# A change to a kernel

A Trainium2 kernel in raw Bass. Each change is traced through the code before it is run; then its result is given, and at the end why.

## The inputs

From the reference program:

~~~python
kernel_name = 'mk_decoder_preln_d2_seqx_r4_00a3cb'
~~~

The reference program's inputs, by name, type and shape:

~~~text
x: float32 [4, 512, 256]
ctx_1024: float32 [4, 1024, 256]
L0_attn_Wq: float32 [256, 256]
L0_attn_bq: float32 [256]
L0_attn_Wk: float32 [256, 256]
L0_attn_bk: float32 [256]
L0_attn_Wv: float32 [256, 256]
L0_attn_bv: float32 [256]
L0_xattn_gamma_media: float32 [256]
L0_xattn_beta_media: float32 [256]
L0_xattn_gamma_lat: float32 [256]
L0_xattn_beta_lat: float32 [256]
L0_xattn_Wq: float32 [256, 1024]
L0_xattn_bq: float32 [1024]
L0_xattn_Wkv: float32 [256, 2048]
L0_xattn_bkv: float32 [2048]
L0_xattn_Wo: float32 [1024, 256]
L0_xattn_bo: float32 [256]
L0_ffn_w1: float32 [1024, 256]
L0_ffn_conv_w: float32 [1024, 1, 3]
L0_ffn_conv_b: float32 [1024]
L0_ffn_w2: float32 [256, 1024]
L1_attn_Wq: float32 [256, 256]
L1_attn_bq: float32 [256]
L1_attn_Wk: float32 [256, 256]
L1_attn_bk: float32 [256]
L1_attn_Wv: float32 [256, 256]
L1_attn_bv: float32 [256]
L1_attn_Wo: float32 [256, 256]
L1_attn_bo: float32 [256]
L1_xattn_Wq: float32 [256, 256]
L1_xattn_bq: float32 [256]
L1_xattn_Wk: float32 [256, 256]
L1_xattn_bk: float32 [256]
L1_xattn_Wv: float32 [256, 256]
L1_xattn_bv: float32 [256]
L1_xattn_Wo: float32 [256, 256]
L1_xattn_bo: float32 [256]
L1_ffn_Wg: float32 [256, 8]
L1_ffn_bg: float32 [8]
L1_ffn_W1: float32 [8, 256, 256]
L1_ffn_b1: float32 [8, 256]
L1_ffn_W2: float32 [8, 256, 256]
L1_ffn_b2: float32 [8, 256]
~~~

## The kernel

This version passes the check below. Parts that the changes do not touch are left out, as marked.

~~~python
import concourse.bass as bass
import numpy as np
from concourse import mybir
from contextlib import ExitStack
F32 = mybir.dt.float32
F16 = mybir.dt.float16
ALU = mybir.AluOpType
ACT = mybir.ActivationFunctionType
AX = mybir.AxisListType
B, S, D = 4, 512, 256
NCTX = 1024
P = 128
NT = S // P
DC = D // P
HID = 1024
NM = HID // P
XH, XD = 8, 128
XIN = XH * XD
NKV = NCTX + S
KT_TILES = NKV // P
LH, LD = 16, 16
KR = 96
NE = 8
OWN_PER_BATCH = 187
BL = 64
ROUND = 1.5 * 2.0 ** 23
RESIDENT = [("aq", DC, D), ("ak", DC, D), ("av", DC, D), ("xq", DC, XIN), ("xkv", DC, 2 * XIN),
# ... lines 28 to 34 left out
NW = _n
WCH = 8
assert NW % WCH == 0
WC = NW // WCH
EW = 2 * DC * D
# ... lines 40 to 46 left out
NCOL = _n
# ... lines 48 to 51 left out
NROW = _n
class Signal:
    def __init__(self, nc, ctx, name, per_batch=0, credit=0):
        self.sem = ctx.enter_context(nc.semaphore(name))
        self.per_batch, self.credit = per_batch, credit
    def at(self, b, n):
        return b * self.per_batch + n + self.credit
class Order:
    def __init__(self, eng, sem):
        self.eng, self.sem, self.n, self.base, self.open = eng, sem, 0, 0, []
    def mark(self, ins):
        self.n += 1
        ins.then_inc(self.sem, 1)
    def wait(self, lag=0):
        self.eng.wait_ge(self.sem, self.base + self.n - lag)
    def link(self, ins):
        self.mark(ins)
        self.wait()
    def enter(self, i, first, per_turn):
        self.open.append((self.n, self.base, per_turn))
        self.base = self.base + (i - first) * per_turn
    def leave(self, turns):
        n, base, per_turn = self.open.pop()
        assert self.n - n == per_turn, (self.n - n, per_turn)
        self.n, self.base = n + per_turn * turns, base
def decoder(nc, x_dram, ctx_dram, ctxT_dram, w_dram, moe_in, tern_in, col_in, row_in, b2_in, mask_in,
            rope_q_in, rope_k_in, ident_in, ident16_in, out):
    c_ = ExitStack()
    with c_:
        def sb(name, shape, dt=F32):
            return c_.enter_context(nc.sbuf_tensor(name, shape, dt))
        def sig(name, per_batch=0, credit=0):
            return Signal(nc, c_, name, per_batch, credit)
# ... lines 85 to 114 left out
        ARENA = 97 * 1024
        arena = sb("arena", [P, ARENA // 4])
        class Layout:
            def __init__(self, at=0):
                self.at = at
            def take(self, shape, dt=F32):
                n = int(np.prod(shape)) * (4 if dt == F32 else 2)
                assert n % 4 == 0 and self.at + n <= ARENA, (self.at, n)
                v = arena[:, self.at // 4:(self.at + n) // 4]
                self.at += n
                if dt != F32:
                    v = v.bitcast(dt)
                names = "abcd"[:len(shape)]
                if len(shape) > 1:
                    v = v.rearrange("p (" + " ".join(names) + ") -> p " + " ".join(names),
                                    **{k: s for k, s in zip(names, shape)})
                return v
            def pair(self, shape):
                return self.take(shape, F16), self.take(shape, F16)
# ... lines 134 to 158 left out
        on = lay.take([NT, P])
# ... lines 160 to 168 left out
        qs = lay.take([LH, S], F16)
        ks = lay.take([LH, NCTX], F16)
        VW = 2 * LD + 2
# ... lines 172 to 179 left out
        dq = lay.pair([DC, S])
        dk = lay.pair([DC, NCTX])
        rt = lay.take([2, 2, S])
# ... lines 183 to 189 left out
        ps = c_.enter_context(nc.psum_tensor("ps", [P, 8, 512], F32))
        def banks(k, n):
            return ps[:, k:k + n, :].rearrange("p k n -> p (k n)")
        ew_d = nc.dram_tensor("ew_d", (2, P, NE * EW), F16, kind="Internal").ap()
        qd = nc.dram_tensor("qd", (2, D, S), F16, kind="Internal").ap()
        kd = nc.dram_tensor("kd", (2, D, NCTX), F16, kind="Internal").ap()
        const_in, pads_set = sig("const_in"), sig("pads_set")
        w_in = [sig(f"w_in{i}") for i in range(2)]
        w_hi, w_lo = sig("w_hi"), sig("w_lo", 0, 1)
        ew_out = [sig(f"ew_out{i}", 0, 1) for i in range(2)]
        t_in, t_sum, t_all, t_done = sig("t_in"), sig("t_sum"), sig("t_all"), sig("t_done")
        y_in = sig("y_in", 16)
        x_in, ctx_in_s, craw_in, ew_in = (sig("x_in", 16), sig("ctx_in", 16), sig("craw_in", 16),
                                          sig("ew_in", 32))
        x_out = sig("x_out", 16, 1)
        k_out, q_out, qk_in = sig("k_out", 6 * 16), sig("q_out", 4 * 16), sig("qk_in", 15 * 16)
        var_ready, rstd_ready = sig("var_ready", 9), sig("rstd_ready", 9)
        y_ready, y_t, y_hi, y_lo = sig("y_ready", 10), sig("y_t", 20, 1), sig("y_hi", 20), sig("y_lo", 20)
        aff_done = sig("aff_done", 6)
        a_proj, a_q, a_hi, a_lo = sig("a_proj", 7), sig("a_q", 2), sig("a_hi", 7), sig("a_lo", 7)
        a_scores, a_max, a_exp = sig("a_scores", 1), sig("a_max", 1), sig("a_exp", 1)
        a_pt, a_pthi, a_ptlo, a_out = sig("a_pt", 1), sig("a_pthi", 1), sig("a_ptlo", 1), sig("a_out", 1)
        NU = 8 * XH
        NTI = NT * XH
        u_mm, u_hi, u_lo, u_q = sig("u_mm", NU), sig("u_hi", NU), sig("u_lo", NU, 1), sig("u_q", XH)
        s_mm, s_max, s_exp = sig("s_mm", NTI), sig("s_max", NTI), sig("s_exp", NTI)
        pt_mm, pt_hi, pt_lo = sig("pt_mm", 3 * NTI), sig("pt_hi", 3 * NTI), sig("pt_lo", 3 * NTI)
        o_mm, o_done = sig("o_mm", NTI), sig("o_done", NTI, 1)
# ... lines 218 to 222 left out
        lq_mm, lq_q, lq_hi, lq_lo = sig("lq_mm", 4), sig("lq_q", 2), sig("lq_hi", 4), sig("lq_lo", 4)
        rows_zero = sig("rows_zero", 2)
        cr_hi, cr_lo = sig("cr_hi", DC), sig("cr_lo", DC)
        rp_mm, rp_mul, rp_sum, rp_hi, rp_lo = sig("rp_mm", 6), sig("rp_mul", 6), sig("rp_sum", 6), sig("rp_hi", 6), sig("rp_lo", 6, 1)
        lv_mm, lv_hi, lv_lo = sig("lv_mm", 6), sig("lv_hi", 6), sig("lv_lo", 6)
        ones_set = sig("ones_set", 1)
        UD, UE = 32, 64
        UN = UD + UE
        ls_mm, ls_max, ls_exp = sig("ls_mm", UN), sig("ls_max", UN), sig("ls_exp", UN)
# ... lines 232 to 240 left out
        def W(name, c, n0, n):
            width = next(w_ for k_, _, w_ in RESIDENT if k_ == name)
            at = OFF[name] + c * width + n0
            return wh[:, bass.ds(at, n)], wl[:, bass.ds(at, n)]
        def C(name, i=0):
            return col[:, bass.ds(COL[name] + i, 1)]
        def R(name, n=D):
            return row[:, ROW[name]:ROW[name] + n]
        def both(pair, *at):
            return tuple(t[at] for t in pair)
        def rows4(v_, n=NT):
            return v_.unsqueeze(1).to_broadcast([P, n, v_.shape[-1]])
        def alone(eng):
            eng.sem_inc(passed.sem, 1)
        CTX_AT = (7, 0)
        FIRST = (0, 1, 4, 5, 2, 3, 6)
        CTX_DST = [both(cT, slice(None), slice(None), slice(512 * k, 512 * k + 512)) for k in range(3)]
        FIRST_BANK = (6, 5, 4, 3, 7, 2, 6)
        VALUE_BANK = (2, 3, 0, 1)
        XS = float(np.float32(XD ** -0.5))
        MODES = [dict(nk=S, heads=2, bodies=8, first=0, body0=0), dict(nk=NCTX, heads=1, bodies=16, first=UD, body0=8)]
        block = c_.enter_context(nc.Block())
        @block.sync
        def _(sp):
# ... lines 265 to 268 left out
            for dst, src in consts:
                sp.dma_start(dst[:], src).then_inc(const_in.sem, 16)
            for k in range(2):
                sp.dma_start(tstage[k], tern_in[k]).then_inc(t_in.sem, 16)
# ... lines 273 to 277 left out
            with sp.Fori(0, 2) as it:
# ... lines 279 to 283 left out
                for s_ in range(2):
                    sp.wait_ge(w_lo.sem, w_lo.at(0, WCH + 2 * it + s_ + 1))
                    alone(sp)
                    for part in range(2):
                        sp.dma_start(ew_d[part, :, bass.ds(it * 4 * EW + s_ * 2 * EW, 2 * EW)],
                                     est[s_][part]).then_inc(ew_out[s_].sem, 16)
            sp.wait_ge(w_lo.sem, w_lo.at(0, WCH + 4))
            for s_ in range(2):
                sp.wait_ge(ew_out[s_].sem, ew_out[s_].at(0, 64))
            sp.wait_ge(t_done.sem, 2)
            with sp.Fori(0, B) as b:
                sp.wait_ge(x_out.sem, x_out.at(b, 0))
                alone(sp)
                sp.dma_start(x[:], x_dram[bass.ds(b, 1)].rearrange("b (i p) d -> p (b i) d", p=P)).then_inc(x_in.sem, 16)
                sp.wait_ge(e_added.sem, e_added.at(b, 0))
                alone(sp)
                sp.dma_start(ctx_tok, ctx_dram[bass.ds(b, 1)].rearrange("b (i p) d -> p (b i) d", p=P)).then_inc(ctx_in_s.sem, 16)
                sp.wait_ge(xo_added.sem, xo_added.at(b, 1))
                alone(sp)
                sp.dma_start(craw, ctxT_dram[bass.ds(b, 1)].rearrange("b (c p) t -> p (b c) t", p=P)).then_inc(craw_in.sem, 16)
                def send(split, d_, src, n, c0, c1, done):
                    sp.wait_ge(split[0].sem, split[0].at(b, split[1]))
                    alone(sp)
                    for part in range(2):
                        sp.dma_start(d_[part, P * c0:P * c1, 0:n].rearrange("(c p) t -> p c t", p=P),
                                     src[part][:, c0:c1, 0:n]).then_inc(done.sem, 16)
                def stack(sent, count, d_, heads, n, c0, c1):
                    sp.wait_ge(sent.sem, sent.at(b, 16 * count))
                    alone(sp)
                    sp.wait_ge(rows_zero.sem, rows_zero.at(b, 2))
                    alone(sp)
                    for r_, part in enumerate((0, 1, 0) if d_ is qd else (0, 0, 1)):
                        sp.dma_start(heads[16 * r_:16 * r_ + 16, P // LD * c0:P // LD * c1, 0:n],
                                     d_[part, P * c0:P * c1, 0:n].rearrange("(h d) t -> d h t", d=LD))\
                          .then_inc(qk_in.sem, 16)
                send((lq_lo, 2), kd, dk, S, 0, 2, k_out)
                send((lq_lo, 4), qd, dq, S, 0, 2, q_out)
                stack(k_out, 2, kd, ks, S, 0, 2)
                stack(q_out, 2, qd, qs, S, 0, 2)
                for c in range(DC):
                    send((rp_lo, 2 * c + 2), kd, dk, NCTX, c, c + 1, k_out)
                    sp.wait_ge(ls_mm.sem, ls_mm.at(b, UD))
                    alone(sp)
                    stack(k_out, 4 + 2 * c, kd, ks, NCTX, c, c + 1)
                send((rp_lo, 6), qd, dq, S, 0, 2, q_out)
                stack(q_out, 4, qd, qs, S, 0, 2)
                sp.wait_ge(ls_mm.sem, ls_mm.at(b, UN))
                for part in range(2):
                    sp.dma_start(ew[:, part, :], ew_d[part]).then_inc(ew_in.sem, 16)
                sp.wait_ge(e_added.sem, e_added.at(b, NE))
                alone(sp)
                sp.dma_start(out[bass.ds(b, 1)].rearrange("b (i p) d -> p (b i) d", p=P), x[:]).then_inc(x_out.sem, 16)
            sp.wait_ge(x_out.sem, x_out.at(B, 0))
        @block.gpsimd
        def _(pool):
            def zero_rows(t):
                nc.gpsimd.memset(t[0:KR].rearrange("p h t -> p (h t)").bitcast(F32), 0.0).then_inc(rows_zero.sem, 1)
            nc.gpsimd.memset(ones[:], 1.0).then_inc(pads_set.sem, 1)
# ... lines 342 to 345 left out
            def add_rotated(b, j):
                pool.wait_ge(rp_mul.sem, rp_mul.at(b, j + 1))
                nc.gpsimd.tensor_tensor(rt[:, j % 2, 0, :], rt[:, j % 2, 0, :], rt[:, j % 2, 1, :], ALU.add)\
                  .then_inc(rp_sum.sem, 1)
# ... lines 350 to 369 left out
        def _(pe):
            mm = nc.tensor.matmul
            pe.sem_inc(y_t.sem, 1)
            def product(out_, pairs):
                last, n = None, len(pairs)
                for k, ((lh, ll), (rh, rl_)) in enumerate(pairs):
                    mm(out_, lh, rh, start=(k == 0), stop=False)
                    mm(out_, lh, rl_, start=False, stop=False)
                    last = mm(out_, ll, rh, start=False, stop=(k == n - 1))
                return last
            def keep_warm(n, bank):
                for _ in range(n):
                    mm(ps[:, bank, :], ident16[:], wh[:, 0:512], start=True, stop=True)
            def transpose_y(b, k, at=(0, 1)):
                pe.wait_ge(y_ready.sem, y_ready.at(b, k + 1))
                for c in range(DC):
                    for i in range(NT):
                        last = nc.tensor.transpose(ps[:, at[c], P * i:P * i + P], y[:, i, P * c:P * c + P], ident[:])
                    last.then_inc(y_t.sem, 1)
# ... lines 389 to 444 left out
            def scores(b, par, i):
                for t in range(3):
                    last = product(ps[:, t, :], [(both(qT[par], slice(None), slice(P * i, P * i + P)),
                                                  both(kT[par], slice(None), slice(512 * t, 512 * t + 512)))])
                last.then_inc(s_mm.sem, 1)
            def project(tiles, heads):
                for i in tiles:
                    for h in heads:
                        (oh, ol), (wh_, wl_) = both(oT, slice(None), h, slice(P * i, P * i + P)), W("xo", h, 0, D)
                        d_ = ps[:, i, 0:D]
                        mm(d_, oh, wh_, start=(h == 0), stop=False)
                        mm(d_, oh, wl_, start=False, stop=False)
                        last = mm(d_, ol, wh_, start=False, stop=(h == XH - 1))
                return last
# ... lines 459 to 516 left out
            def bitnet(b):
                transpose_y(b, 4)
                pe.wait_ge(y_lo.sem, y_lo.at(b, 10))
                def early_transposes(m):
                    pe.wait_ge(h_silu.sem, h_silu.at(b, m + 1))
                    for i in range(2):
                        last = nc.tensor.transpose(ps[:, 4 + 2 * i + m // 4, P * (m % 4):P * (m % 4) + P],
                                                   g[:, m, P * i:P * i + P], ident[:])
                        if m == NM - 1:
                            last.then_inc(g_t.sem, 1)
# ... lines 527 to 544 left out
                for j in range(NT + 1):
# ... lines 546 to 553 left out
                    if j >= 1:
# ... lines 555 to 561 left out
                        last.then_inc(f_mm.sem, 1)
            def unit_scores(b, mode, it, k, ahead=0):
                kk = k + ahead
                it, kk = it + kk // 4, kk % 4
                u = mode["first"] + it * 4 + kk
                if not (isinstance(it, int) and it == 0 and kk < 2):
                    pe.wait_ge(ls_exp.sem, ls_exp.at(b, u - 1))
                for t in range(2):
                    if mode["heads"] == 2:
                        h, i, k0 = 2 * it + kk // 2, 2 * (kk % 2) + t, 0
                    else:
                        h, i, k0 = it, kk, 512 * t
                    last = mm(ps[:, 2 * (kk % 2) + t, :], qs[0:KR, bass.ds(h, 1), P * i:P * i + P].rearrange("p a n -> p (a n)"),
                              ks[0:KR, bass.ds(h, 1), k0:k0 + 512].rearrange("p a n -> p (a n)"), start=True, stop=True)
                last.then_inc(ls_mm.sem, 1)
            def unit_transpose(b, mode, it, k, ahead=0):
                kk = k + ahead
                it, kk = it + kk // 4, kk % 4
                u = mode["first"] + it * 4 + kk
                pe.wait_ge(ls_exp.sem, ls_exp.at(b, u + 1))
                for g_ in range(2):
                    if not (isinstance(it, int) and it + kk == 0):
                        pe.wait_ge(lt_lo.sem, lt_lo.at(b, 2 * u - 1 + g_))
                    for t in range(4):
                        n = 4 * g_ + t
                        last = nc.tensor.transpose(ps[:, 4 + g_, P * t:P * t + P], lp[:, kk % 2, P * n:P * n + P], ident[:])
                    last.then_inc(lt_mm.sem, 1)
            def unit_out(b, mode, it, k):
                u = mode["first"] + it * 4 + k
                pe.wait_ge(lt_lo.sem, lt_lo.at(b, 2 * (u + 1)))
                if k == 0:
                    pe.wait_ge(lo_done.sem, lo_done.at(b, mode["body0"] + it))
                two = mode["heads"] == 2
                nkt = mode["nk"] // P
                for t in range(2 if two else 1):
                    i = 2 * (k % 2) + t if two else k
                    h = 2 * it + k // 2 if two else it
                    o0 = (i * 2 + k // 2) * VW if two else i * VW
                    for kt in range(nkt):
                        n = t * nkt + kt
                        hi, lo = (part[:, n, :] for part in lpT[k % 2])
                        mm(ps[:, 6, o0:o0 + VW - 1], hi,
                           v16[:, kt, bass.ds(h, 1), 0:VW - 1].rearrange("p a n -> p (a n)"), start=(kt == 0), stop=False)
                        last = mm(ps[:, 6, o0:o0 + 1 + LD], lo,
                                  v16[:, kt, bass.ds(h, 1), 0:1 + LD].rearrange("p a n -> p (a n)"), start=False, stop=(kt == nkt - 1))
                last.then_inc(lo_mm.sem, 1)
            def attend(b, m_):
                mode = MODES[m_]
                pe.wait_ge(lv_lo.sem, lv_lo.at(b, (2, 6)[m_]))
                pe.wait_ge(qk_in.sem, qk_in.at(b, (96, 240)[m_]))
                for u in range(3):
                    unit_scores(b, mode, 0, u)
                nb = mode["bodies"]
                unit_transpose(b, mode, 0, 0)
                unit_scores(b, mode, 0, 3)
                with pe.Fori(0, nb - 1) as it:
                    for k in range(4):
                        unit_transpose(b, mode, it, k, 1)
                        unit_scores(b, mode, it, k, 4)
                        unit_out(b, mode, it, k)
                for k in range(4):
                    if k < 3:
                        unit_transpose(b, mode, nb - 1, k, 1)
                    unit_out(b, mode, nb - 1, k)
                if m_ == 0:
                    pe.wait_ge(cr_lo.sem, cr_lo.at(b, DC))
                    rope_product(b, 0)
                else:
                    keep_warm(12, 0)
                transpose_y(b, 6 + 2 * m_)
                if m_ == 0:
                    rope_product(b, 1)
                pe.wait_ge(y_lo.sem, y_lo.at(b, 2 * (7 + 2 * m_)))
                for i in range(NT):
                    last = product(ps[:, 2 + i // 2, D * (i % 2):D * (i % 2) + D],
                                   [(both(yT, slice(None), c, slice(P * i, P * i + P)), W(("so", "co")[m_], c, 0, D))
                                    for c in range(DC)])
                last.then_inc(lx_mm.sem, 1)
            def self_attention(b):
                pe.wait_ge(var_ready.sem, var_ready.at(b, 7))
                keep_warm(8, 4)
                transpose_y(b, 5)
                pe.wait_ge(y_lo.sem, y_lo.at(b, 12))
                for j, (name, m) in enumerate([("sk", 0), ("sk", 1), ("sq", 0), ("sq", 1)]):
                    product(ps[:, 2 + j, :], [(W(name, c, P * m, P), both(yT, slice(None), c)) for c in range(DC)])\
                        .then_inc(lq_mm.sem, 1)
                for i in range(NT):
                    last = product(ps[:, 6 + i // 2, D * (i % 2):D * (i % 2) + D],
                                   [(both(yT, slice(None), c, slice(P * i, P * i + P)), W("sv", c, 0, D)) for c in range(DC)])
                    if i % 2:
                        last.then_inc(lv_mm.sem, 1)
                attend(b, 0)
            def rope_product(b, j):
                if j >= 2:
                    pe.wait_ge(rp_mul.sem, rp_mul.at(b, j - 1))
                m = j - 4 if j >= 4 else j // 2
                t0 = 512 * (j % 2)
                src = [both(yT, slice(None), c) if j >= 4 else both(crT, slice(None), c, slice(t0, t0 + 512)) for c in range(DC)]
                for s_, name in enumerate((("cq", "cqs") if j >= 4 else ("ck", "cks"))):
                    last = product(ps[:, 4 + 2 * (j % 2) + s_, :], [(W(name, c, P * m, P), src[c]) for c in range(DC)])
                last.then_inc(rp_mm.sem, 1)
# ... lines 663 to 676 left out
            def expert_hidden(b, e, par):
                for m in range(DC):
                    last = product(ps[:, 2 * par + m, :],
                                   [(tuple(ew[:, part, bass.ds(e * EW + D * c + P * m, P)] for part in range(2)),
                                     both(yT, slice(None), c)) for c in range(DC)])
                    last.then_inc(e_h.sem, 1)
            def expert_out(b, e, par):
                pe.wait_ge(e_split.sem, e_split.at(b, e + 1))
                for i in range(NT):
                    last = product(ps[:, 4 + 2 * par + i // 2, D * (i % 2):D * (i % 2) + D],
                                   [(both(hgT[par], slice(None), c, slice(P * i, P * i + P)),
                                     tuple(ew[:, part, bass.ds(e * EW + DC * D + D * c, D)] for part in range(2)))
                                    for c in range(DC)])
                last.then_inc(e_y.sem, 1)
# ... lines 691 to 727 left out
        def _(act):
            A = nc.scalar.activation
            act.sem_inc(lo_done.sem, 1)
            with act.Fori(0, WCH // 2) as it:
                for s_ in range(2):
                    act.wait_ge(w_in[s_].sem, 16 * it + 16)
                    A(wh[:, bass.ds((2 * it + s_) * WC, WC)], stage[:, s_, 0:WC], ACT.Copy).then_inc(w_hi.sem, 1)
            with act.Fori(0, 2) as it:
                for s_ in range(2):
                    act.wait_ge(w_in[s_].sem, 16 * (WCH // 2) + 16 * it + 16)
                    act.wait_ge(ew_out[s_].sem, ew_out[s_].at(0, 32 * it))
                    A(est[s_][0], stage[:, s_, :], ACT.Copy).then_inc(w_hi.sem, 1)
            act.wait_ge(const_in.sem, 16 * 8)
            A(b2h[:], b2[:], ACT.Copy).then_inc(w_hi.sem, 1)
            def load_table(slot, func):
                A(warm[:, slot:slot + 1], col[:, 0:1], func)
            def split_hi(b, k, dst, bias=None, aff_k=None):
                for c in range(DC):
                    if aff_k is not None:
                        act.wait_ge(aff_done.sem, aff_done.at(b, 2 * aff_k + c + 1))
                        A(dst[0][:, c, :], aff[:, c, :], ACT.Copy).then_inc(y_hi.sem, 1)
                        continue
                    act.wait_ge(y_t.sem, y_t.at(b, 2 * k + c + 1))
                    if bias:
                        A(dst[0][:, c, :], ps[:, c, :], ACT.Identity, bias=C(bias, c)).then_inc(y_hi.sem, 1)
                    else:
                        A(dst[0][:, c, :], ps[:, c, :], ACT.Copy).then_inc(y_hi.sem, 1)
# ... lines 755 to 777 left out
            def unit_hi(b, h, par, k, n, bank=7):
# ... lines 779 to 789 left out
                else:
                    A(oT[0][:, bass.ds(h, 1), :].rearrange("p a n -> p (a n)"), ps[:, bank, :], ACT.Identity,
                      bias=C("xbv", h)).then_inc(u_hi.sem, 1)
            def exps(b, n, i):
                act.wait_ge(s_max.sem, s_max.at(b, n + 1))
                A(xp, banks(0, 3), ACT.Exp, bias=nm[:, i:i + 1], accum_out=sums[:, i:i + 1]).then_inc(s_exp.sem, 1)
            def head(b, h, par, last_head):
                for i in range(NT):
# ... lines 798 to 823 left out
            def bitnet(b):
                load_table(1, ACT.Silu)
                split_hi(b, 4, yT)
                def silu(m):
                    act.wait_ge(h_conv.sem, h_conv.at(b, m + 1))
                    A(g[:, m, :], conv[:, m % 2, 2, :], ACT.Silu).then_inc(h_silu.sem, 1)
                for m in range(NM):
                    act.wait_ge(h_mm.sem, h_mm.at(b, m + 1))
                    if m >= 3:
                        act.wait_ge(h_conv.sem, h_conv.at(b, m - 2))
                    A(hp[:, m % 3, 1:1 + S], ps[:, 2 + m % 2, :], ACT.Copy, scale=mw[:, 0:1]).then_inc(h_pad.sem, 1)
                    if m >= 2:
                        silu(m - 2)
                silu(NM - 2)
                silu(NM - 1)
                def scaled(i):
                    act.wait_ge(g_scale.sem, g_scale.at(b, i + 1))
                    A(gt[:, i % 2, :], banks(4 + 2 * (i % 2), 2), ACT.Identity, bias=C("round"),
                      scale=quant[:, 1, 2, i:i + 1]).then_inc(g_scaled.sem, 1)
# ... lines 843 to 850 left out
            def values_hi(b, n, t, bank):
                act.wait_ge(lv_mm.sem, lv_mm.at(b, n + 1))
                A(v16[:, 2 * t:2 * t + 2, :, 1:1 + LD], ps[:, bank, :].rearrange("p (t h d) -> p t h d", t=2, d=LD), ACT.Copy)\
                    .then_inc(lv_hi.sem, 1)
            def unit_exp(b, mode, it, k, ahead=0):
                kk = k + ahead
                it, kk = it + kk // 4, kk % 4
                u = mode["first"] + it * 4 + kk
                act.wait_ge(ls_max.sem, ls_max.at(b, u + 1))
                if mode["heads"] == 2:
                    for t in range(2):
                        last = A(lp[:, kk % 2, 512 * t:512 * t + 512], ps[:, 2 * (kk % 2) + t, :], ACT.Exp,
                                 bias=nm[:, 2 * kk + t:2 * kk + t + 1])
                else:
                    last = A(lp[:, kk % 2, :], banks(2 * (kk % 2), 2), ACT.Exp, bias=nm[:, 2 * kk:2 * kk + 1])
                last.then_inc(ls_exp.sem, 1)
            def unit_hi_l(b, mode, it, k, more):
                u = mode["first"] + it * 4 + k
                if more:
                    unit_exp(b, mode, it, k, 1)
                for g_ in range(2):
                    act.wait_ge(lt_mm.sem, lt_mm.at(b, 2 * u + g_ + 1))
                    A(lpT[k % 2][0][:, 4 * g_:4 * g_ + 4, :].rearrange("p a n -> p (a n)"), ps[:, 4 + g_, :], ACT.Copy)\
                        .then_inc(lt_hi.sem, 1)
            def body_out(b, mode, it):
                act.wait_ge(lo_mm.sem, lo_mm.at(b, mode["first"] + it * 4 + 4))
                alone(act)
                hb = mode["heads"]
                src = ps[:, 6, 0:NT * hb * VW].rearrange("p (t h n) -> p t h n", t=NT, h=hb)
                A(os_[:, :, bass.ds(it * hb, hb), 0:VW - 1], src[:, :, :, 0:VW - 1], ACT.Copy).then_inc(lo_done.sem, 1)
            def attend(b, m_):
                mode = MODES[m_]
                nb = mode["bodies"]
                unit_exp(b, mode, 0, 0)
                for k in range(4):
                    unit_hi_l(b, mode, 0, k, True)
                with act.Fori(1, nb - 1) as it:
                    for k in range(4):
                        unit_hi_l(b, mode, it, k, True)
                        if k == 0:
                            body_out(b, mode, it - 1)
                for k in range(4):
                    unit_hi_l(b, mode, nb - 1, k, k < 3)
                    if k == 0:
                        body_out(b, mode, nb - 2)
                body_out(b, mode, nb - 1)
                split_hi(b, 6 + 2 * m_, yT, bias=("sbv", "cbv")[m_])
                if m_ == 0:
                    for j in range(2):
                        rotated_hi(b, j)
            def rotated_hi(b, j):
                act.wait_ge(rp_sum.sem, rp_sum.at(b, j + 1))
                t0 = 512 * (j % 2)
                dst = dq[0][:, j - 4, :] if j >= 4 else dk[0][:, j // 2, t0:t0 + 512]
                A(dst, rt[:, j % 2, 0, :], ACT.Copy).then_inc(rp_hi.sem, 1)
            def self_attention(b):
                load_table(2, ACT.Exp)
                split_hi(b, 5, yT)
                for j in range(4):
                    if j < 2:
                        act.wait_ge(lq_mm.sem, lq_mm.at(b, j + 1))
                        A(dk[0][:, j, 0:S], ps[:, 2 + j, :], ACT.Identity, bias=C("sbk", j)).then_inc(lq_hi.sem, 1)
                    else:
                        act.wait_ge(lq_q.sem, lq_q.at(b, j - 1))
                        A(dq[0][:, j - 2, :], rt[:, 0, j - 2, :], ACT.Copy).then_inc(lq_hi.sem, 1)
                act.wait_ge(ones_set.sem, ones_set.at(b, 1))
                for t in range(2):
                    values_hi(b, t, t, 6 + t)
                act.wait_ge(craw_in.sem, craw_in.at(b, 16))
                for c in range(DC):
                    A(crT[0][:, c, :], craw[:, c, :], ACT.Copy).then_inc(cr_hi.sem, 1)
                attend(b, 0)
            def cross_attention(b):
                split_hi(b, 7, yT)
                for j in range(2, 6):
                    rotated_hi(b, j)
                for t in range(4):
                    values_hi(b, 2 + t, t, VALUE_BANK[t])
                attend(b, 1)
            def routed(b):
                load_table(3, ACT.Gelu)
                split_hi(b, 9, yT)
                act.wait_ge(r_oT.sem, r_oT.at(b, 1))
                A(mT[0:NE, :], ps[0:NE, 3, :], ACT.Copy).then_inc(r_mT.sem, 1)
                with act.Fori(0, NE // 2) as it:
                    for s_ in range(2):
                        act.wait_ge(e_split.sem, e_split.at(b, 2 * it))
                        for m in range(DC):
                            act.wait_ge(e_h.sem, e_h.at(b, 4 * it + 2 * s_ + m + 1))
                            alone(act)
                            A(hg[:, s_, m, :], ps[:, 2 * s_ + m, :], ACT.Gelu,
                              bias=C("b1", (2 * it + s_) * DC + m)).then_inc(e_gelu.sem, 1)
            with act.Fori(0, B) as b:
                windowed(b)
# ... lines 945 to 950 left out
        def _(dve):
            V = nc.vector
            own = Order(dve, dve_own.sem)
            TT, TS_, STT = V.tensor_tensor, V.tensor_scalar, V.scalar_tensor_tensor
            for signal in (w_lo, u_lo, o_done, e_added, e_split, rp_lo):
                dve.sem_inc(signal.sem, 1)
            for k in range(2):
                dve.wait_ge(t_in.sem, 32)
                V.tensor_reduce(wsum[:, k:k + 1], tstage[k], AX.X, ALU.add, apply_absolute_value=True).then_inc(t_sum.sem, 1)
            with dve.Fori(0, WCH // 2) as it:
                for s_ in range(2):
                    dve.wait_ge(w_hi.sem, 2 * it + s_ + 1)
                    at = bass.ds((2 * it + s_) * WC, WC)
                    TT(wl[:, at], stage[:, s_, 0:WC], wh[:, at], ALU.subtract).then_inc(w_lo.sem, 1)
            with dve.Fori(0, 2) as it:
                for s_ in range(2):
                    dve.wait_ge(w_hi.sem, WCH + 2 * it + s_ + 1)
                    TT(est[s_][1], stage[:, s_, :], est[s_][0], ALU.subtract).then_inc(w_lo.sem, 1)
            dve.wait_ge(t_all.sem, 1)
            own.link(TS_(mw[:], ps[:, 0, 0:2], 1.0 / (D * HID), 1e-5, ALU.mult, ALU.max))
            own.link(V.reciprocal(msc[:], mw[:]))
            for k in range(2):
                own.link(TS_(tstage[k], tstage[k], msc[:, k:k + 1], ROUND, ALU.mult, ALU.add))
                own.link(TS_(tstage[k], tstage[k], ROUND, -1.0, ALU.subtract, ALU.max))
                TS_(tern[:, k, :], tstage[k], 1.0, None, ALU.min).then_inc(t_done.sem, 1)
            dve.wait_ge(w_hi.sem, WCH + 5)
            own.link(TT(b2l[:], b2[:], b2h[:], ALU.subtract))
            dve.wait_ge(const_in.sem, 16 * 8)
            def moments(b, k, src):
                for i in range(NT):
                    own.mark(V.bn_stats(st[:, i, :], src[:, i, :]))
                own.wait()
                alone(dve)
                for i in range(NT):
                    own.mark(V.bn_aggr(mv[:, i, :], st[:, i, :]))
                own.wait()
                TS_(ve[:], mv[:, :, 1], 1e-5, None, ALU.add).then_inc(var_ready.sem, 1)
            def normalise(b, k, src, dst):
                dve.wait_ge(rstd_ready.sem, rstd_ready.at(b, k + 1))
                for i in range(NT):
                    last = TS_(dst[:, i, :], src[:, i, :], mv[:, i, 0:1], rstd[:, i:i + 1], ALU.subtract, ALU.mult)
                return last
            def norm(b, k, src, dst):
                moments(b, k, src)
                return normalise(b, k, src, dst)
            def affine(b, k, aff_k, at=(0, 1)):
                gn, bn = (("gm", "bm"), ("gm", "bm"), ("gl", "bl"))[aff_k]
                for c in range(DC):
                    dve.wait_ge(y_t.sem, y_t.at(b, 2 * k + c + 1))
                    TS_(aff[:, c, :], ps[:, at[c], :], C(gn, c), C(bn, c), ALU.mult, ALU.add).then_inc(aff_done.sem, 1)
            def split_lo(b, k, dst, bias=None, aff_k=None):
                for c in range(DC):
                    dve.wait_ge(y_hi.sem, y_hi.at(b, 2 * k + c + 1))
                    if aff_k is not None:
                        ins = TT(dst[1][:, c, :], aff[:, c, :], dst[0][:, c, :], ALU.subtract)
                    elif bias:
                        ins = STT(dst[1][:, c, :], ps[:, c, :], C(bias, c), dst[0][:, c, :], ALU.add, ALU.subtract)
                    else:
                        ins = TT(dst[1][:, c, :], ps[:, c, :], dst[0][:, c, :], ALU.subtract)
                    ins.then_inc(y_lo.sem, 1)
            def add_rows(bias):
                own.link(TT(x[:], x[:], rows4(R(bias)), ALU.add))
# ... lines 1013 to 1072 left out
            def maxes(b, n, i):
                dve.wait_ge(s_mm.sem, s_mm.at(b, n + 1))
                V.tensor_reduce(nm[:, i:i + 1], banks(0, 3), AX.X, ALU.max, negate=True).then_inc(s_max.sem, 1)
# ... lines 1076 to 1136 left out
            def bitnet(b):
# ... lines 1138 to 1151 left out
                def tap(m, k):
                    src, dst = hp[:, m % 3, k:k + S], conv[:, m % 2, k, :]
                    if k == 0:
                        dve.wait_ge(h_pad.sem, h_pad.at(b, m + 1))
                        own.mark(TS_(dst, src, C("cw", 3 * m), C("cb", m), ALU.mult, ALU.add))
                        return
                    ins = STT(dst, src, C("cw", 3 * m + k), conv[:, m % 2, k - 1, :], ALU.mult, ALU.add)
                    if k == 1:
                        own.mark(ins)
                    else:
                        ins.then_inc(h_conv.sem, 1)
# ... lines 1163 to 1175 left out
                def row_scales(i):
                    dve.wait_ge(g_t.sem, g_t.at(b, i + 1))
                    return scales(quant[:, 1, :, i:i + 1], banks(4 + 2 * (i % 2), 2).unsqueeze(1), mw[:, 1:2], g_scale)
                def quantise(i):
                    q = i % 2
                    dve.wait_ge(g_scaled.sem, g_scaled.at(b, i + 1))
                    own.mark(TS_(gt[:, q, :], gt[:, q, :], ROUND, -128.0, ALU.subtract, ALU.max))
                    if i >= 2:
                        dve.wait_ge(gq_t.sem, gq_t.at(b, i - 1))
                    own.wait()
                    TS_(gi[:, q, :], gt[:, q, :], 127.0, None, ALU.min).then_inc(g_quant.sem, 1)
                def add_tile(j, iv):
                    dve.wait_ge(f_mm.sem, f_mm.at(b, j + 1))
                    STT(x[:, j, :], ps[:, 2 + j % 2, 0:D], iv, x[:, j, :], ALU.mult, ALU.add).then_inc(f_added.sem, 1)
                ivs = [row_scales(0), row_scales(1)]
                for i in range(2, NT):
# ... lines 1192 to 1199 left out
            def values_lo(b, n, t, bank):
                dve.wait_ge(lv_hi.sem, lv_hi.at(b, n + 1))
                TT(v16[:, 2 * t:2 * t + 2, :, 1 + LD:1 + 2 * LD], ps[:, bank, :].rearrange("p (t h d) -> p t h d", t=2, d=LD),
                   v16[:, 2 * t:2 * t + 2, :, 1:1 + LD], ALU.subtract).then_inc(lv_lo.sem, 1)
            def unit_max(b, mode, it, k, ahead=0):
                kk = k + ahead
                it, kk = it + kk // 4, kk % 4
                u = mode["first"] + it * 4 + kk
                dve.wait_ge(ls_mm.sem, ls_mm.at(b, u + 1))
                src = banks(2 * (kk % 2), 2)
                if mode["heads"] == 2:
                    src = src.rearrange("p (t n) -> p t n", t=2)
                V.tensor_reduce(nm[:, 2 * kk:2 * kk + mode["heads"]], src, AX.X, ALU.max, negate=True).then_inc(ls_max.sem, 1)
            def unit_lo_l(b, mode, it, k, more):
                u = mode["first"] + it * 4 + k
                if more:
                    unit_max(b, mode, it, k, 2)
                for g_ in range(2):
                    dve.wait_ge(lt_hi.sem, lt_hi.at(b, 2 * u + g_ + 1))
                    sl = slice(4 * g_, 4 * g_ + 4)
                    TT(lpT[k % 2][1][:, sl, :].rearrange("p a n -> p (a n)"), ps[:, 4 + g_, :],
                       lpT[k % 2][0][:, sl, :].rearrange("p a n -> p (a n)"), ALU.subtract).then_inc(lt_lo.sem, 1)
            def rotate(b, j):
                dve.wait_ge(rp_mm.sem, rp_mm.at(b, j + 1))
                if j >= 2:
                    dve.wait_ge(rp_lo.sem, rp_lo.at(b, j - 1))
                m = j - 4 if j >= 4 else j // 2
                t0 = 512 * (j % 2)
# ... lines 1228 to 1233 left out
                if j >= 4:
                    dve.wait_ge(rp_mul.sem, rp_mul.at(b, j + 1))
                    dve.wait_ge(rp_sum.sem, rp_sum.at(b, j))
                    TT(r_[:, 0, :], r_[:, 0, :], r_[:, 1, :], ALU.add).then_inc(rp_sum.sem, 1)
            def rotated_lo(b, j):
                dve.wait_ge(rp_hi.sem, rp_hi.at(b, j + 1))
                t0 = 512 * (j % 2)
                hi, lo = (t[:, j - 4, :] if j >= 4 else t[:, j // 2, t0:t0 + 512] for t in (dq if j >= 4 else dk))
                TT(lo, rt[:, j % 2, 0, :], hi, ALU.subtract).then_inc(rp_lo.sem, 1)
            def attend(b, m_):
                mode = MODES[m_]
                nb = mode["bodies"]
                for u in range(2):
                    unit_max(b, mode, 0, u)
                with dve.Fori(0, nb - 1) as it:
                    for k in range(4):
                        unit_lo_l(b, mode, it, k, True)
                for k in range(4):
                    unit_lo_l(b, mode, nb - 1, k, k < 2)
                dve.wait_ge(lo_done.sem, lo_done.at(b, mode["body0"] + nb))
                own.mark(V.reciprocal(rl[:].rearrange("p (t h) -> p t h", t=NT), os_[:, :, :, 0]))
                yv = y[:].rearrange("p t (h d) -> p t h d", d=LD)
                own.link(TT(yv, os_[:, :, :, 1:1 + LD], os_[:, :, :, 1 + LD:1 + 2 * LD], ALU.add))
                yh = y[:].rearrange("p t (h d) -> p (t h) d", d=LD)
                TT(yh, yh, rl[:].unsqueeze(2).to_broadcast([P, NT * LH, LD]), ALU.mult).then_inc(y_ready.sem, 1)
                split_lo(b, 6 + 2 * m_, yT, bias=("sbv", "cbv")[m_])
                add_rows(("sbo", "cbo")[m_])
                if m_ == 0:
                    rotate(b, 0)
                dve.wait_ge(lx_mm.sem, lx_mm.at(b, m_ + 1))
                TT(x[:], banks(2, 2).rearrange("p (a n) -> p a n", a=NT), x[:], ALU.add).then_inc(lx_added.sem, 1)
                dve.wait_ge(lx_added.sem, lx_added.at(b, m_ + 1))
            def self_attention(b):
                norm(b, 6, x, y).then_inc(y_ready.sem, 1)
                split_lo(b, 5, yT)
                V.memset(v16[:, :, :, 0:1], 1.0).then_inc(ones_set.sem, 1)
                for j in range(2):
                    dve.wait_ge(lq_hi.sem, lq_hi.at(b, j + 1))
                    STT(dk[1][:, j, 0:S], ps[:, 2 + j, :], C("sbk", j), dk[0][:, j, 0:S], ALU.add, ALU.subtract).then_inc(lq_lo.sem, 1)
                for j in range(2):
                    dve.wait_ge(lq_mm.sem, lq_mm.at(b, j + 3))
                    TS_(rt[:, 0, j, :], ps[:, 4 + j, :], C("sbq", j), LD ** -0.5, ALU.add, ALU.mult).then_inc(lq_q.sem, 1)
                for j in range(2):
                    dve.wait_ge(lq_hi.sem, lq_hi.at(b, j + 3))
                    TT(dq[1][:, j, :], rt[:, 0, j, :], dq[0][:, j, :], ALU.subtract).then_inc(lq_lo.sem, 1)
                for t in range(2):
                    values_lo(b, t, t, 6 + t)
                for c in range(DC):
                    dve.wait_ge(cr_hi.sem, cr_hi.at(b, c + 1))
                    TT(crT[1][:, c, :], craw[:, c, :], crT[0][:, c, :], ALU.subtract).then_inc(cr_lo.sem, 1)
                attend(b, 0)
            def cross_attention(b):
                moments(b, 7, x)
                rotate(b, 1)
                rotated_lo(b, 0)
                normalise(b, 7, x, y).then_inc(y_ready.sem, 1)
                rotated_lo(b, 1)
# ... lines 1291 to 1299 left out
            def split_hidden(b, e, par):
                dve.wait_ge(e_gelu.sem, e_gelu.at(b, 2 * e + 2))
                own.link(V.tensor_copy(hgT[par][0], hg[:, par, :, :]))
                TT(hgT[par][1], hg[:, par, :, :], hgT[par][0], ALU.subtract).then_inc(e_split.sem, 1)
            def add_expert(b, e, par):
                dve.wait_ge(e_y.sem, e_y.at(b, e + 1))
                for i in range(NT):
                    last = STT(x[:, i, :], ps[:, 4 + 2 * par + i // 2, D * (i % 2):D * (i % 2) + D],
                               lg[:, 4, i, bass.ds(e, 1)], x[:, i, :], ALU.mult, ALU.add)
                last.then_inc(e_added.sem, 1)
                dve.wait_ge(e_added.sem, e_added.at(b, e + 1))
# ... lines 1311 to 1342 left out
def chunks(w):
    k, n = w.shape
    return w.reshape(k // P, P, n).transpose(1, 0, 2).reshape(P, -1)
def columns(v_):
    return v_.reshape(-1, P).T
def swap_halves(w):
    s = w.shape
    return w.reshape(s[:-1] + (LH, 2, LD // 2))[..., ::-1, :].reshape(s)
def window_mask():
    q, c = np.arange(P)[:, None], np.arange(2 * P)[None, :]
    near = (c // BL >= q // BL) & (c // BL <= q // BL + 2)
    m = np.zeros((P, 4, 2 * P), np.float32)
    for p_ in range(4):
        token = P * p_ - BL + c
        m[:, p_, :] = np.where(near & (token >= 0) & (token < S), 0.0, -1e30)
    return m
def rope_table(n, scale):
    inv = np.float32(1.0) / np.float32(10000.0) ** (np.arange(0, LD, 2, dtype=np.float32) / np.float32(LD))
    t = np.arange(n, dtype=np.float32)
    f = np.outer(np.float32(10.0) * (t / np.float32(n)), inv).astype(np.float32)
    cos, sin = np.cos(f).T, np.sin(f).T
    c = np.tile(np.concatenate([cos, cos]), (P // LD, 1))
    s = np.tile(np.concatenate([-sin, sin]), (P // LD, 1))
    return (np.stack([c, s], 1) * scale).astype(np.float32)
def kernel(**inputs):
# ... lines 1368 to 1400 left out
    aps = [nc.dram_tensor(k, v_.shape, mybir.dt.from_np(v_.dtype), kind="ExternalInput").ap() for k, v_ in arrays.items()]
    out = nc.dram_tensor("out", (B, S, D), F32, kind="ExternalOutput").ap()
# ... lines 1403 to 1406 left out
~~~

## The check

Each version is built for the chip and then run in the instruction-level simulator with its race detector on. The run must end, and the outputs must be finite and agree with the reference within bounds. A version can fail by a data race, a semaphore race, a deadlock, NaN or inf, wrong values, a read of memory that it has not written, or a refusal by the build. The simulator fills memory that was never written with NaN and refuses most reads of bytes that still belong to an earlier tile. The race detector takes semaphore waits and drains, with what follows from them, as order. Queue order serves between TensorE's matmuls and transposes, except in the row-tile case below; on another engine it does not order a compute instruction's write after an earlier compute instruction's read, whatever the distance. It also counts as data races, when nothing orders them, two engines on one PSUM bank and 32-partition quadrant, reads included; two matmuls from different row tiles of one tiling mode into one bank and quadrant; and two Pool instructions in which different Q7 cores both read or both write the same 16 partitions, the cores being counted from each operand's start partition. A wait on an engine's compute instruction covers its earlier compute instructions. Most reads of SBUF or PSUM bytes last written under another tensor's name are refused, padding included.

## Change 1, to the kernel above

~~~diff
--- before.py
+++ after.py
@@ -202,7 +202,8 @@
         x_in, ctx_in_s, craw_in, ew_in = (sig("x_in", 16), sig("ctx_in", 16), sig("craw_in", 16),
                                           sig("ew_in", 32))
         x_out = sig("x_out", 16, 1)
-        k_out, q_out, qk_in = sig("k_out", 6 * 16), sig("q_out", 4 * 16), sig("qk_in", 15 * 16)
+        k_out, q_out = sig("k_out", 8 * 16), sig("q_out", 8 * 16)
+        qk_in = [sig(f"qk_in{c}", 12 * 16) for c in range(DC)]
         var_ready, rstd_ready = sig("var_ready", 9), sig("rstd_ready", 9)
         y_ready, y_t, y_hi, y_lo = sig("y_ready", 10), sig("y_t", 20, 1), sig("y_hi", 20), sig("y_lo", 20)
         aff_done = sig("aff_done", 6)
@@ -301,32 +302,33 @@
                 sp.wait_ge(xo_added.sem, xo_added.at(b, 1))
                 alone(sp)
                 sp.dma_start(craw, ctxT_dram[bass.ds(b, 1)].rearrange("b (c p) t -> p (b c) t", p=P)).then_inc(craw_in.sem, 16)
-                def send(split, d_, src, n, c0, c1, done):
+                def send(split, d_, src, n, c, done):
                     sp.wait_ge(split[0].sem, split[0].at(b, split[1]))
                     alone(sp)
                     for part in range(2):
-                        sp.dma_start(d_[part, P * c0:P * c1, 0:n].rearrange("(c p) t -> p c t", p=P),
-                                     src[part][:, c0:c1, 0:n]).then_inc(done.sem, 16)
-                def stack(sent, count, d_, heads, n, c0, c1):
+                        sp.dma_start(d_[part, P * c:P * c + P, 0:n], src[part][:, c, 0:n]).then_inc(done.sem, 16)
+                def stack(sent, count, d_, heads, n, c):
                     sp.wait_ge(sent.sem, sent.at(b, 16 * count))
                     alone(sp)
                     sp.wait_ge(rows_zero.sem, rows_zero.at(b, 2))
                     alone(sp)
                     for r_, part in enumerate((0, 1, 0) if d_ is qd else (0, 0, 1)):
-                        sp.dma_start(heads[16 * r_:16 * r_ + 16, P // LD * c0:P // LD * c1, 0:n],
-                                     d_[part, P * c0:P * c1, 0:n].rearrange("(h d) t -> d h t", d=LD))\
-                          .then_inc(qk_in.sem, 16)
-                send((lq_lo, 2), kd, dk, S, 0, 2, k_out)
-                send((lq_lo, 4), qd, dq, S, 0, 2, q_out)
-                stack(k_out, 2, kd, ks, S, 0, 2)
-                stack(q_out, 2, qd, qs, S, 0, 2)
+                        sp.dma_start(heads[16 * r_:16 * r_ + 16, P // LD * c:P // LD * c + P // LD, 0:n],
+                                     d_[part, P * c:P * c + P, 0:n].rearrange("(h d) t -> d h t", d=LD))\
+                          .then_inc(qk_in[c].sem, 16)
                 for c in range(DC):
-                    send((rp_lo, 2 * c + 2), kd, dk, NCTX, c, c + 1, k_out)
+                    send((lq_lo, 2 * c + 1), kd, dk, S, c, k_out)
+                    send((lq_lo, 2 * c + 2), qd, dq, S, c, q_out)
+                    stack(k_out, 2 * c + 2, kd, ks, S, c)
+                    stack(q_out, 2 * c + 2, qd, qs, S, c)
+                for c in range(DC):
+                    send((rp_lo, 2 * c + 2), kd, dk, NCTX, c, k_out)
                     sp.wait_ge(ls_mm.sem, ls_mm.at(b, UD))
                     alone(sp)
-                    stack(k_out, 4 + 2 * c, kd, ks, NCTX, c, c + 1)
-                send((rp_lo, 6), qd, dq, S, 0, 2, q_out)
-                stack(q_out, 4, qd, qs, S, 0, 2)
+                    stack(k_out, 6 + 2 * c, kd, ks, NCTX, c)
+                for c in range(DC):
+                    send((rp_lo, 5 + c), qd, dq, S, c, q_out)
+                    stack(q_out, 6 + 2 * c, qd, qs, S, c)
                 sp.wait_ge(ls_mm.sem, ls_mm.at(b, UN))
                 for part in range(2):
                     sp.dma_start(ew[:, part, :], ew_d[part]).then_inc(ew_in.sem, 16)
@@ -608,17 +610,21 @@
             def attend(b, m_):
                 mode = MODES[m_]
                 pe.wait_ge(lv_lo.sem, lv_lo.at(b, (2, 6)[m_]))
-                pe.wait_ge(qk_in.sem, qk_in.at(b, (96, 240)[m_]))
+                pe.wait_ge(qk_in[0].sem, qk_in[0].at(b, 96 * (m_ + 1)))
                 for u in range(3):
                     unit_scores(b, mode, 0, u)
                 nb = mode["bodies"]
                 unit_transpose(b, mode, 0, 0)
                 unit_scores(b, mode, 0, 3)
-                with pe.Fori(0, nb - 1) as it:
-                    for k in range(4):
-                        unit_transpose(b, mode, it, k, 1)
-                        unit_scores(b, mode, it, k, 4)
-                        unit_out(b, mode, it, k)
+                for i0, i1 in ((0, nb // 2 - 1), (nb // 2 - 1, nb - 1)):
+                    if i0:
+                        pe.wait_ge(qk_in[1].sem, qk_in[1].at(b, 96 * (m_ + 1)))
+                        alone(pe)
+                    with pe.Fori(i0, i1) as it:
+                        for k in range(4):
+                            unit_transpose(b, mode, it, k, 1)
+                            unit_scores(b, mode, it, k, 4)
+                            unit_out(b, mode, it, k)
                 for k in range(4):
                     if k < 3:
                         unit_transpose(b, mode, nb - 1, k, 1)
@@ -642,7 +648,7 @@
                 keep_warm(8, 4)
                 transpose_y(b, 5)
                 pe.wait_ge(y_lo.sem, y_lo.at(b, 12))
-                for j, (name, m) in enumerate([("sk", 0), ("sk", 1), ("sq", 0), ("sq", 1)]):
+                for j, (name, m) in enumerate([("sk", 0), ("sq", 0), ("sk", 1), ("sq", 1)]):
                     product(ps[:, 2 + j, :], [(W(name, c, P * m, P), both(yT, slice(None), c)) for c in range(DC)])\
                         .then_inc(lq_mm.sem, 1)
                 for i in range(NT):
@@ -881,6 +887,8 @@
             def attend(b, m_):
                 mode = MODES[m_]
                 nb = mode["bodies"]
+                for sent in (k_out, q_out):
+                    act.wait_ge(sent.sem, sent.at(b, 64 * (m_ + 1)))
                 unit_exp(b, mode, 0, 0)
                 for k in range(4):
                     unit_hi_l(b, mode, 0, k, True)
@@ -906,13 +914,11 @@
             def self_attention(b):
                 load_table(2, ACT.Exp)
                 split_hi(b, 5, yT)
-                for j in range(4):
-                    if j < 2:
-                        act.wait_ge(lq_mm.sem, lq_mm.at(b, j + 1))
-                        A(dk[0][:, j, 0:S], ps[:, 2 + j, :], ACT.Identity, bias=C("sbk", j)).then_inc(lq_hi.sem, 1)
-                    else:
-                        act.wait_ge(lq_q.sem, lq_q.at(b, j - 1))
-                        A(dq[0][:, j - 2, :], rt[:, 0, j - 2, :], ACT.Copy).then_inc(lq_hi.sem, 1)
+                for c in range(DC):
+                    act.wait_ge(lq_mm.sem, lq_mm.at(b, 2 * c + 1))
+                    A(dk[0][:, c, 0:S], ps[:, 2 + 2 * c, :], ACT.Identity, bias=C("sbk", c)).then_inc(lq_hi.sem, 1)
+                    act.wait_ge(lq_q.sem, lq_q.at(b, c + 1))
+                    A(dq[0][:, c, :], rt[:, 0, c, :], ACT.Copy).then_inc(lq_hi.sem, 1)
                 act.wait_ge(ones_set.sem, ones_set.at(b, 1))
                 for t in range(2):
                     values_hi(b, t, t, 6 + t)
@@ -1267,15 +1273,14 @@
                 norm(b, 6, x, y).then_inc(y_ready.sem, 1)
                 split_lo(b, 5, yT)
                 V.memset(v16[:, :, :, 0:1], 1.0).then_inc(ones_set.sem, 1)
-                for j in range(2):
-                    dve.wait_ge(lq_hi.sem, lq_hi.at(b, j + 1))
-                    STT(dk[1][:, j, 0:S], ps[:, 2 + j, :], C("sbk", j), dk[0][:, j, 0:S], ALU.add, ALU.subtract).then_inc(lq_lo.sem, 1)
-                for j in range(2):
-                    dve.wait_ge(lq_mm.sem, lq_mm.at(b, j + 3))
-                    TS_(rt[:, 0, j, :], ps[:, 4 + j, :], C("sbq", j), LD ** -0.5, ALU.add, ALU.mult).then_inc(lq_q.sem, 1)
-                for j in range(2):
-                    dve.wait_ge(lq_hi.sem, lq_hi.at(b, j + 3))
-                    TT(dq[1][:, j, :], rt[:, 0, j, :], dq[0][:, j, :], ALU.subtract).then_inc(lq_lo.sem, 1)
+                for c in range(DC):
+                    dve.wait_ge(lq_hi.sem, lq_hi.at(b, 2 * c + 1))
+                    STT(dk[1][:, c, 0:S], ps[:, 2 + 2 * c, :], C("sbk", c), dk[0][:, c, 0:S], ALU.add, ALU.subtract)\
+                        .then_inc(lq_lo.sem, 1)
+                    dve.wait_ge(lq_mm.sem, lq_mm.at(b, 2 * c + 2))
+                    TS_(rt[:, 0, c, :], ps[:, 3 + 2 * c, :], C("sbq", c), LD ** -0.5, ALU.add, ALU.mult).then_inc(lq_q.sem, 1)
+                    dve.wait_ge(lq_hi.sem, lq_hi.at(b, 2 * c + 2))
+                    TT(dq[1][:, c, :], rt[:, 0, c, :], dq[0][:, c, :], ALU.subtract).then_inc(lq_lo.sem, 1)
                 for t in range(2):
                     values_lo(b, t, t, 6 + t)
                 for c in range(DC):
~~~

### Trace

1. The hunks in order:
   - Signals: `k_out` and `q_out` go to 8*16 per batch. `qk_in` becomes a list of two, 12*16 each.
   - `sync`: `send` and `stack` take one chunk `c`. Mode 0 runs k and q per chunk, and the cross q is sent per chunk.
   - PE `attend`: waits for `qk_in[0]`. The `Fori` is split in two, with a `qk_in[1]` wait between.
   - PE `self_attention`: product order is sk0, sq0, sk1, sq1 in banks 2, 3, 4, 5.
   - ACT `attend`: new waits on `k_out` and `q_out` at 64*(m_+1).
   - ACT and DVE `self_attention`: k/q interleaved per chunk, with new banks and counts.

2. Do the DMA totals match the constants? Mode 0 sends two parts for each of two chunks on each signal: 4 DMAs, 64. Mode 1 adds 64, which gives 128 = 8*16. Each chunk's `stack` issues 3 DMAs for k and 3 for q in mode 0, 96 on `qk_in[c]`. Mode 1 repeats this: 192 = 12*16. All agree.

3. Could a wait be met by mixed DMAs? `stack(k_out, 2 * c + 2, ...)` waits for 32 at c=0 and 64 at c=1. The c=1 sends are issued only after SP has passed both c=0 stack waits, so 32 means exactly the c=0 pair. In mode 1, `6 + 2 * c` gives 96 and 128 for `k_out`, and c=1 is sent after c=0's wait. `q_out` likewise: 96, then 128. Each awaited value is the full sum of everything issued, so the Trainium skill's warning on two in-flight DMAs sharing one semaphore does not bite.

4. `qk_in` at the PE: 96 on `qk_in[0]` is all six chunk-0 stacks. The next increment comes in mode 1, after SP waits on `ls_mm.at(b, UD)`, which the PE reaches only past its mode 0 waits. At 192 the next increment belongs to batch b+1, behind `lq_lo`, so behind the PE's next-batch work. `qk_in[1]` follows the same chain. No competing increments.

5. Does every score read an arrived head? Chunk 0 fills heads 0..7.
   - Mode 0: nb=8, ranges (0,3) and (3,7). The prologue takes it=0, heads 0 and 1. `unit_scores(b, mode, it, k, 4)` at it=0 takes body 1, heads 2 and 3; at it=2, body 3, heads 6 and 7. After the `qk_in[1]` wait, it=3 takes body 4, heads 8 and 9; it=6 takes body 7, heads 14 and 15.
   - Mode 1: nb=16, ranges (0,7) and (7,15), h=it. it=6 scores head 7, and after the wait it=7 scores head 8. it=14 scores head 15.
   The split lies exactly on the chunk boundary, and the trips still total nb-1.

6. The PE reads `qs`/`ks` heads 0..7 while DMAs fill heads 8..15. `heads[16 * r_:..., P // LD * c:...]` covers other free-dimension bytes, and rows 48..95 come from the zeroing, which SP awaited through `rows_zero`. Disjoint.

7. Products and counts: `lq_mm` 1 is sk0 in bank 2, 2 is sq0 in 3, 3 is sk1 in 4, 4 is sq1 in 5. ACT at c waits for 2c+1 and reads bank 2+2c. DVE waits for `lq_hi` 2c+1, reads the same bank, then waits for `lq_mm` 2c+2 and reads 3+2c. ACT copies `rt` after `lq_q` c+1, giving `lq_hi` 2c+2. DVE then writes `dq[1]`. `lq_lo` runs k0=1, q0=2, k1=3, q1=4, matching `send` at 2c+1 and 2c+2. The handshake alternates without a cycle: each wait names work already issued before it on the other engine.

8. Do two engines meet on one bank? DVE reads bank 2 after ACT's read has counted in `lq_hi`. ACT at bank 4 may run beside DVE at bank 3, different banks. The PE writes bank 5, or 6 and 7, while others are on lower banks.

9. The earlier start of `attend` is the suspicious part: are c=1's bank 4 and 5 reads done before `unit_transpose` writes banks 4 and 5? `pe.wait_ge(lv_lo.sem, lv_lo.at(b, (2, 6)[m_]))` counts `values_lo`, which DVE issues after both chunks. A wait on an engine's compute instruction covers its earlier compute instructions, and DVE itself waited for ACT's `lq_hi`. It covers banks 2 and 3 for u=1, and 6 and 7 also.

10. `dk` and `dq` may still be read by the c=1 sends when scoring starts. Who overwrites those arena bytes? Part of the layout is left out, so whether `lp`, `lpT` or `os_` alias them is not visible. ACT waits for `k_out` 64 and `q_out` 64 before its first `unit_exp`. `lp` and `lpT[0]` come from ACT after that, and `lpT[1]` on DVE follows `lt_hi`. `rotated_hi` later writes `dk`/`dq` behind the same waits, and `rotated_lo` behind `rp_hi`. DVE's `unit_max` can run before those waits but writes only `nm`, which the latent attention's `maxes` uses too.

11. Mode 1, c=1: could ACT's wait for 128 hang? SP reaches those sends on `rp_lo` 4, 5 and 6, and on `ls_mm` UD, none of which waits for ACT's `attend(b, 1)`. `rp_lo` 4+1 is j=4, which wrote `dq` chunk 0 and 6 is j=5. The order of the `rotated_lo` calls after j=1 is left out. In mode 0 the c=1 sends need `lq_lo` 3 and 4, reached before ACT enters `attend`. No cycle.

12. DRAM reuse: does the mode 1 `kd` write meet mode 0 stack reads? `rp_lo` 2 comes after DVE's `attend(b, 0)`, whose `lo_done` rests on all PE bodies, past both `qk_in` waits. `qd` follows likewise. The batch b+1 writes rest on the `qk_in[1]` wait for 192 in mode 1.

13. `ks`/`qs` reuse: mode 1 k stacks wait for `ls_mm` UD, and q stacks follow on SP. The next batch's stacks come after SP's `UN` wait. The `ew` load also follows `UN`, with all sends awaited by the stacks. Pool's zeroing lines are left out. The `rows_zero` wait still precedes every stack.

14. Operands: `d_[part, P * c:P * c + P, 0:n]` is [128, n] against `src[part][:, c, 0:n]`, [128, n], same dtype. The stacked shape is [16, 8, n] on both sides. One semaphore is added. All legal.

15. Weighing: nothing found fails on any schedule. The riskiest new access is scoring while chunk-1 sends still read `dk`/`dq` and DVE finishes banks 4 and 5. ACT's `sent.at(b, 64 * (m_ + 1))` and the PE's `lv_lo` wait close it. The remaining doubt lies in left-out arena and Pool lines. The forecast is a pass.

Verdict before the run: it passes the check (chance of passing: 82 in 100).

### Result

The version passed the check.

## Why change 1 passed

A near version failed with a data race:

~~~text
RaceCondition: Single-core race (core 0)
WRITE(arena) without proper synchronization with prior op READ(arena) that updates k_out to 64, but this WRITE only waited on k_out >= 32. The prior op is SDMA packets on HWDGE queue of SP (qSPDynamicHW) engines 0,1,2,3,4,5,6,7,8,9,10,11,12,13,14,15 (#44 on engine 0).
Prior Instruction I-218 :  SP DMACopy out=[dt.float16@kd_set+393216:[[1024, 128], [1, 512]]] in=[dt.float16@arena_set+34048:[[49664, 128], [1, 512]]] queue=qSPDynamicHW mode=Copy oob_is_err=True cce_op=AluOpType.bypass single_packet=False ant_dge_precooked=True  update:S[k_out]+=16
[cut]
~~~

From that version to this one:

~~~diff
--- before.py
+++ after.py
@@ -620,4 +620,5 @@
                     if i0:
                         pe.wait_ge(qk_in[1].sem, qk_in[1].at(b, 96 * (m_ + 1)))
+                        alone(pe)
                     with pe.Fori(i0, i1) as it:
                         for k in range(4):
@@ -887,4 +888,6 @@
                 mode = MODES[m_]
                 nb = mode["bodies"]
+                for sent in (k_out, q_out):
+                    act.wait_ge(sent.sem, sent.at(b, 64 * (m_ + 1)))
                 unit_exp(b, mode, 0, 0)
                 for k in range(4):
~~~

The weak place is the start of `attend`. Before the change the PE's single wait `qk_in.at(b, (96, 240)[m_])` stood behind every stack, and each stack behind a wait for its sends, so no chunk's send could still be reading `dk` or `dq` once scoring began. Now the PE waits only for `qk_in[0]`, which stands behind `k_out` at 32 in mode 0; chunk 1's sends may still be reading.

The near version lacked the ACT waits. It also lacked `alone(pe)` after the PE's second wait, a bare increment of another semaphore that orders nothing against `k_out`. Its message names a DMA from `arena` into `kd` that brings `k_out` to 64, and a WRITE to `arena` ordered only after `k_out >= 32`. The message as printed does not name the writer. Of the added lines only ACT's waits concern `k_out`, so the write lies at or behind ACT's first `unit_exp`: a buffer overlaying `dk`, such as `lp`. Which one is not shown, since the arena layout is partly left out.

In this version `act.wait_ge(sent.sem, sent.at(b, 64 * (m_ + 1)))` precedes the first `unit_exp`, for both signals. The PE's transposes wait on `ls_exp`, ACT's `lpT` writes on `lt_mm`, and DVE's on `lt_hi`, so these all inherit it. The rule comes from the message: a compute instruction's write over bytes that an SP DMA reads must be ordered after that DMA's completion, by a wait or what follows from one, and here `k_out >= 32` did not show it. The Trainium skill's DMA page agrees that only the full 16 per DMA means completion.

On a chip. No chip run of this version is shown, and a pass in the simulator leaves that open.

The trace in hindsight. The forecast was right, and step 10 decided it: it asked who overwrites `dk`/`dq` and closed it with ACT's waits. Step 4's "which the PE reaches only past its mode 0 waits" holds, since unit 31 is scored in the second loop.

Step 12 holds: `rotated_lo(b, 1)`, which brings `rp_lo` to 2, is in `cross_attention`, after DVE's `attend(b, 0)`.

Step 8 is false in "ACT at bank 4 may run beside DVE at bank 3": before it reads bank 4, ACT waits for `lq_q` 1, which DVE's read of bank 3 raises. No collision follows either way.

Step 10 is loose in its names: ACT writes `lpT[k % 2][0]` and DVE writes `lpT[k % 2][1]`, not `lpT[0]` and `lpT[1]`.

Step 11's "reached before ACT enters `attend`" is not guaranteed: DVE raises `lq_lo` 4, and ACT does not wait for it before `attend`. No hang follows, because DVE needs only `lq_hi` 4 for it, which ACT gives earlier.

Steps 10, 11 and 13 rested on left-out lines (arena layout, later `rotated_lo` calls, Pool's zeroing). The pass settles these for the simulator.

To carry over. When one completion wait is split so that consumers start after the first part, check that every buffer overlaying the later parts' DMA sources is still written only after those DMAs are known complete.
